# A change to a kernel

A Trainium2 kernel in raw Bass. Each change is traced through the code before it is run; then its result is given, and at the end why.

## The inputs

The reference program's inputs, by name, type and shape:

~~~text
L0_attn_hidden_states: float32 [16, 512, 256]
L0_attn_in_proj_w: float32 [1024, 256]
L0_attn_conv_w: float32 [512, 64, 4]
L0_attn_conv_b: float32 [512]
L0_attn_ln_g: float32 [512]
L0_attn_ln_b: float32 [512]
L0_attn_fc_w: float32 [256, 512]
L0_attn_fc_b: float32 [256]
L0_attn_cproj_w: float32 [512, 256]
L0_attn_cproj_b: float32 [512]
L0_attn_out_w: float32 [256, 512]
L0_ffn_wf: float32 [256, 256]
L0_ffn_uf: float32 [256, 256]
L0_ffn_bf: float32 [256]
L0_ffn_wi: float32 [256, 256]
L0_ffn_ui: float32 [256, 256]
L0_ffn_bi: float32 [256]
L0_ffn_wc: float32 [256, 256]
L0_ffn_uc: float32 [256, 256]
L0_ffn_bc: float32 [256]
L0_ffn_wo: float32 [256, 256]
L0_ffn_uo: float32 [256, 256]
L0_ffn_bo: float32 [256]
L0_ffn_in_c: float32 [256]
L0_c: float32 [16, 256]
L0_wmod: float32 [256, 1536]
L1_attn_w_qkv: float32 [256, 768]
L1_attn_w_out: float32 [256, 256]
L1_attn_head_scales: float32 [16]
L1_attn_head_dirs: float32 [16, 8]
L1_ffn_Wr: float32 [256, 8]
L1_ffn_br: float32 [8]
L1_ffn_W_up: float32 [4, 256, 682]
L1_ffn_b_up: float32 [4, 682]
L1_ffn_W_down: float32 [8, 682, 256]
L1_ffn_b_down: float32 [8, 256]
L1_c: float32 [16, 256]
L1_wmod: float32 [256, 1536]
~~~

## The kernel

This version passes the check below. Parts that the changes do not touch are left out, as marked.

~~~python
from contextlib import ExitStack
import numpy as np
import concourse.bass as bass
from concourse import mybir
F32 = mybir.dt.float32
F32R = mybir.dt.float32r
BF16 = mybir.dt.bfloat16
I32 = mybir.dt.int32
U32 = mybir.dt.uint32
ALU = mybir.AluOpType
ACT = mybir.ActivationFunctionType
AX = mybir.AxisListType
P = 128
NB = 16
T = 512
TT = T // P
D = 256
DK = D // P
NT = NB * TT
INNER = 512
IK = INNER // P
TAPS = 4
EPS = 1e-5
BANK = 512
SHIFT_A, SCALE_A, GATE_A, SHIFT_B, SCALE_B, GATE_B = 0, 2, 4, 6, 8, 10
class Signal:
    def __init__(self, ctx, nc, name, per=1, before=0):
        self.sem = ctx.enter_context(nc.semaphore(name))
        self.per, self.before = per, before
# ... lines 30 to 35 left out
def program(nc, t, out):
    with ExitStack() as outer:
        def keep(name, shape, dt=F32):
            return outer.enter_context(nc.sbuf_tensor(name, shape, dt))
        ps = outer.enter_context(nc.psum_tensor("psum", [P, 8, BANK], F32))
        mem = {
            "x": keep("x_residual", [P, NT, D]),
            "ident": keep("ident", [P, P]),
            "mod0": keep("mod0", [P, 12, NB]),
            "mod1": keep("mod1", [P, 12, NB]),
# ... lines 46 to 53 stand in the diff
        zero_semaphores(nc)
        moe_stage(nc, t, ps, mem, out)
def zero_semaphores(nc):
    used = sorted(nc.released_uncleared_semaphores)
# ... lines 58 to 213 stand in the diff
        def sb(name, shape, dt=F32):
            return ctx.enter_context(nc.sbuf_tensor(name, shape, dt))
        def pair(name, shape):
            return sb(name + "_hi", shape, F32R), sb(name + "_lo", shape, F32R)
        def signal(name, per=1, before=0):
            return Signal(ctx, nc, "mx_" + name, per, before)
        w_in = pair("w_in", [P, DK, 2 * INNER])
        w_conv = pair("w_conv", [P, IK * TAPS, P])
        w_fc = pair("w_fc", [P, IK, D])
        w_out = pair("w_out", [P, IK, D])
        w_comb = pair("w_comb", [P, DK, D])
        conv_b = sb("conv_b", [P, IK])
        neg_g = sb("neg_g", [P, DK])
        fc_bias = sb("fc_bias", [P, DK])
        gate_bias = sb("gate_bias", [P, DK, NB])
# ... lines 229 to 236 stand in the diff
        rstd = sb("rstd", [P, TT])
        xn = sb("xn", [P, TT, D])
        hT = sb("hT", [P, DK, T])
        hT_s = pair("hT", [P, DK, T])
        h_s = pair("h", [P, IK, TAPS - 1 + T])
        gate = sb("gate", [P, IK, T])
# ... lines 243 to 249 left out
        fc = hT
# ... lines 251 to 253 left out
        def bank(slot):
            return ps[:, slot % 8, :]
        pads, x_rest = signal("pads"), signal("x_loaded")
# ... lines 257 to 262 left out
        mp, ms, dv, sq = signal("mean_product"), signal("mean"), signal("dev", IK), signal("square", IK)
        vqp, vqs, vbp, sd, iv = signal("quad_product"), signal("quad"), signal("var"), signal("std"), signal("inv")
# ... lines 265 to 276 stand in the diff
                for n in range(TT):
                    last = pe.transpose(bank(LNT + f)[:, n * P:(n + 1) * P], xn[:, n, f * P:(f + 1) * P], ident[:, :])
            last.then_inc(lnt.sem, 1)
        def pe_h(pe, i, first):
            pe.wait_ge(*hTl(i, DK))
            for m in range(IK):
# ... lines 283 to 286 left out
                for k in range(DK):
                    last = product3(pe, bank(H0 + m), [w[:, k, m * P:(m + 1) * P] for w in w_in],
                                    [h[:, k, :] for h in hT_s], k == 0, k == DK - 1)
                last.then_inc(hp.sem, 1)
        def pe_gate(pe, m):
            for k in range(DK):
                last = product3(pe, bank(GATE0 + m), [w[:, k, INNER + m * P:INNER + (m + 1) * P] for w in w_in],
                                [h[:, k, :] for h in hT_s], k == 0, k == DK - 1)
# ... lines 295 to 300 stand in the diff
                    pe.wait_ge(*dl(i - 1, m))
                pe_gate(pe, m)
            if not first:
# ... lines 304 to 309 stand in the diff
                if m >= 2:
                    pe.wait_ge(*gs(i, m - 1))
                for k in range(TAPS):
                    last = product3(pe, bank(CONV + m), [w[:, m * TAPS + k, :] for w in w_conv],
                                    [h[:, m, k:k + T] for h in h_s], k == 0, k == TAPS - 1)
                last.then_inc(cp.sem, 1)
# ... lines 316 to 322 stand in the diff
                for n, part in enumerate(y_s):
# ... lines 324 to 329 stand in the diff
                                    [h[:, k, :] for h in y_s], k == 0, k == IK - 1)
                last.then_inc(fp.sem, 1)
            for m in range(DK):
                for k in range(IK):
# ... lines 334 to 339 left out
                    if m == 1 and k == 0:
                        pe.wait_ge(*vqs(i, 1))
                        pe.matmul(bank(VB), quads[:, :], quad_sum[:, :], start=True, stop=True).then_inc(vbp.sem, 1)
# ... lines 343 to 356 left out
        def pe_turn_out(pe, i):
            pe.wait_ge(*dl(i, 2))
            for n in range(TT):
                for f in range(DK):
                    last = pe.transpose(bank(OUTT + n // 2)[:, (n % 2) * D + f * P:(n % 2) * D + (f + 1) * P],
                                        delta[:, f, n * P:(n + 1) * P], ident[:, :])
                if n % 2:
# ... lines 364 to 371 stand in the diff
                body(pe, i, False, False)
            body(pe, NB - 1, False, True)
            pe_turn_out(pe, NB - 1)
# ... lines 375 to 392 left out
        def dve_hT_lo(dve, i, first):
            for f in range(DK):
                dve.wait_ge(*hTh(i, f + 1))
                dve.tensor_tensor(hT_s[1][:, f, :], hT[:, f, :], hT_s[0][:, f, :].bitcast(F32),
                                  ALU.subtract).then_inc(hTl.sem, 1)
        def dve_h_lo(dve, i, first):
            for m in range(IK):
                dve.wait_ge(*hh(i, m + 1))
                dve.tensor_tensor(h_s[1][:, m, TAPS - 1:], bank(H0 + m), h_s[0][:, m, TAPS - 1:].bitcast(F32),
                                  ALU.subtract).then_inc(hl.sem, 1)
        def dve_add(dve, i):
            for n in range(2):
                dve.wait_ge(*ot(i, n + 1))
# ... lines 406 to 418 stand in the diff
                    dve.wait_ge(*sq(i - 1, IK))
                dve.wait_ge(*cp(i, m + 1))
                dve.wait_ge(*gs(i, m + 1))
                dve.scalar_tensor_tensor(y[:, m, :], bank(CONV + m), conv_b[:, m:m + 1], gate[:, m, :],
                                         ALU.add, ALU.mult).then_inc(ys.sem, 1)
                if m:
                    dve.wait_ge(*yh(i, m))
                    dve.tensor_tensor(y_s[1][:, m - 1, :], y[:, m - 1, :], y_s[0][:, m - 1, :].bitcast(F32),
                                      ALU.subtract).then_inc(yl.sem, 1)
# ... lines 428 to 433 stand in the diff
                dve.wait_ge(*fp(i, m + 1))
# ... lines 435 to 437 left out
                dve.scalar_tensor_tensor(fc[:, m, :], mean[:, :], neg_g[:, m:m + 1], bank(FC + m),
                                         ALU.mult, ALU.add).then_inc(fc0.sem, 1)
            dve.wait_ge(*sd(i, 1))
            dve.reciprocal(inv[:, :], std[:, :]).then_inc(iv.sem, 1)
            for m in range(DK):
                dve.wait_ge(*iv(i, 1))
                dve.wait_ge(*fc0(i, m + 1))
                dve.tensor_tensor(fc[:, m, :], fc[:, m, :], inv[:, :], ALU.mult).then_inc(fc1.sem, 1)
            if not last_batch:
                dve_h_lo(dve, i + 1, False)
            for m in range(DK):
                dve.wait_ge(*fh(i, m + 1))
                dve.tensor_tensor(fc_s[1][:, m, :], fc[:, m, :], fc_s[0][:, m, :].bitcast(F32),
                                  ALU.subtract).then_inc(fl.sem, 1)
        @block.vector
# ... lines 453 to 465 stand in the diff
            dve.wait_ge(*xs(NB - 1, 2))
        def pool_rstd(pool, i):
            pool.wait_ge(*s_eps(i, 1))
            pool.tensor_tensor(rstd[:, :], var_eps[:, :], mem["neg_half"][:, :], ALU.pow).then_inc(s_pow.sem, 1)
        def pool_body(pool, i, last_batch):
            if not last_batch:
                pool_rstd(pool, i + 1)
            for m in range(IK):
                if m == 0:
                    pool.wait_ge(*ms(i, 1))
# ... lines 476 to 481 stand in the diff
            pool_body(pool, NB - 1, True)
        def act_hT(act, i, first):
            for f in range(DK):
# ... lines 485 to 487 left out
                act.activation(hT[:, f, :], bank(LNT + f), ACT.Identity,
                               bias=mod[:, SHIFT_A + f, bass.ds(i, 1)],
                               scale=mod[:, SCALE_A + f, bass.ds(i, 1)]).then_inc(hTf.sem, 1)
            for f in range(DK):
                act.wait_ge(*hTf(i, f + 1))
                act.activation(hT_s[0][:, f, :], hT[:, f, :], ACT.Copy).then_inc(hTh.sem, 1)
        def act_h_hi(act, i, first):
            for m in range(IK):
                if not first and m == 0:
# ... lines 497 to 502 stand in the diff
                    act.wait_ge(*ys(i - 1, IK))
                act.wait_ge(*gp(i, m + 1))
                act.activation(gate[:, m, :], bank(GATE0 + m), ACT.Silu).then_inc(gs.sem, 1)
# ... lines 506 to 511 stand in the diff
            act.activation(mean[:, :], bank(MEAN), ACT.Copy).then_inc(ms.sem, 1)
# ... lines 513 to 516 left out
            act.activation(quad_sum[:, :], bank(VQ), ACT.Copy).then_inc(vqs.sem, 1)
            act.wait_ge(*vbp(i, 1))
            act.activation(std[:, :], bank(VB), ACT.Sqrt, bias=mem["eps_col"][:, 0:1]).then_inc(sd.sem, 1)
            for m in range(DK):
                act.wait_ge(*fc1(i, m + 1))
                act.activation(fc[:, m, :], fc[:, m, :], ACT.Silu, bias=fc_bias[:, m:m + 1]).then_inc(fa.sem, 1)
            for m in range(DK):
# ... lines 524 to 526 left out
                act.activation(fc_s[0][:, m, :], fc[:, m, :], ACT.Copy).then_inc(fh.sem, 1)
            if not last_batch:
                act_h_hi(act, i + 1, False)
            for m in range(DK):
                act.wait_ge(*op(i, m + 1))
                act.nop(nofuse=True)
                act.activation(delta[:, m, :], bank(OUT + m), ACT.Identity,
                               bias=gate_bias[:, m, bass.ds(i, 1)],
# ... lines 535 to 542 stand in the diff
            act_body(act, NB - 1, False, True)
def recurrent_stage(nc, t, ps, mem):
    x, ident, mod = mem["x"], mem["ident"], mem["mod0"]
    STEPS = NB
    with ExitStack() as ctx:
        def sb(name, shape, dt=F32):
            return ctx.enter_context(nc.sbuf_tensor("rc_" + name, shape, dt))
# ... lines 550 to 561 left out
        with ExitStack() as ctx_w:
            full = [ctx_w.enter_context(nc.sbuf_tensor(f"rc_full{n}", [P, DK, D], F32)) for n in range(4)]
            in_c = ctx_w.enter_context(nc.sbuf_tensor("rc_in_c", [P, DK], F32))
            loaded = [ctx_w.enter_context(nc.semaphore(f"rc_loaded{n}")) for n in range(len(names))]
            small, hi, lo, start = (ctx_w.enter_context(nc.semaphore("rcw_" + n)) for n in ("small", "hi", "lo", "start"))
# ... lines 567 to 580 left out
                def _(act):
                    for n, name in enumerate(names):
                        act.wait_ge(loaded[n], 16)
                        act.activation(w[name][0][:, :, :], full[n % len(full)][:, :, :], ACT.Copy).then_inc(hi, 1)
                @block.vector
                def _(dve):
                    dve.wait_ge(small, 5 * 16)
                    dve.tensor_copy(c[:, :, :], in_c[:, :].unsqueeze(2).to_broadcast([P, DK, T])).then_inc(start, 1)
                    for n, name in enumerate(names):
                        dve.wait_ge(hi, n + 1)
                        dve.tensor_tensor(w[name][1][:, :, :], full[n % len(full)][:, :, :],
                                          w[name][0][:, :, :].bitcast(F32), ALU.subtract).then_inc(lo, 1)
                    dve.wait_ge(start, 1)
                    dve.wait_ge(lo, len(names))
        with ExitStack() as ctx:
# ... lines 596 to 603 left out
            gates = [sb2(ctx, nc, f"rc_gate_{n}", [P, DK, T]) for n in ("forget", "input", "new")]
# ... lines 605 to 615 left out
            def bank(slot):
                return ps[:, slot, :]
# ... lines 618 to 709 left out
            def _(dve):
                dve_layer_norm(dve, 0, True)
                dve_c_lo(dve, -1)
                dve_hT_lo(dve, 0)
                dve_layer_norm(dve, 1, False)
                with dve.Fori(0, STEPS - 2) as i:
                    dve_step(dve, i, False)
                    dve_layer_norm(dve, i + 2, False)
                dve_step(dve, STEPS - 2, False)
                dve_step(dve, STEPS - 1, True)
            def pool_rstd(pool, i):
                pool.wait_ge(*s_eps(i, 1))
                pool.tensor_tensor(rstd[:, :], var_eps[:, :], mem["neg_half"][:, :], ALU.pow).then_inc(s_pow.sem, 1)
# ... lines 723 to 728 left out
            def _(pool):
                pool_rstd(pool, 0)
                pool_rstd(pool, 1)
                with pool.Fori(0, STEPS - 2) as i:
                    pool_new(pool, i)
                    pool_rstd(pool, i + 2)
                pool_new(pool, STEPS - 2)
                pool_new(pool, STEPS - 1)
# ... lines 737 to 770 left out
            def _(act):
                act_c_hi(act, -1)
                act_hT(act, 0)
                act_out(act, 0)
                with act.Fori(0, STEPS - 1) as i:
                    act_step(act, i, False)
                act_step(act, STEPS - 1, True)
                act.wait_ge(*cop(0, 1))
                act.activation(out_c[:, :, :], ps[:, SIDE:SIDE + 2, :], ACT.Copy).then_inc(coe.sem, 1)
                act.wait_ge(*coe(0, 1))
# ... lines 781 to 788 stand in the diff
                    if not first:
                        pool.wait_ge(*th(i - 1, u + 1))
                    pool.tensor_tensor(z[u][:, :, :], out_x[:, :, bass.ds((2 * i + u) * T, T)], out_c[:, :, :],
                                       ALU.add).then_inc(zs.sem, 1)
                step(0, 0, True)
                step(0, 1, True)
                with pool.Fori(1, NB // 2) as i:
# ... lines 796 to 804 left out
            def _(act):
                def step(i, u, first):
# ... lines 807 to 822 left out
            def _(pe):
                def step(i, u, first):
                    pe.wait_ge(*sc(i, u + 1))
                    if not first:
                        pe.wait_ge(*ad(i - 1, u + 1))
                    for n in range(TT):
                        for f in range(DK):
# ... lines 830 to 840 stand in the diff
                    for u in range(2):
                        dve.wait_ge(*tu(i, u + 1))
# ... lines 843 to 848 stand in the diff
HEADS = 16
HD = 16
GROUP = 4
NG = HEADS // GROUP
# ... lines 853 to 856 left out
LOADS = ((0, (0, 3), slice(0, 1)), (0, (3, 5), slice(1, 2)), (0, (5, 6), slice(2, 3)),
# ... lines 858 to 860 left out
def attention_weights(nc, t, ps, mem, wq, wk, wv, wo, ident_b, mask_q, mask_k):
    with ExitStack() as ctx:
        def sb(name, shape, dt=F32):
            return ctx.enter_context(nc.sbuf_tensor("aw_" + name, shape, dt))
        def sem(name):
            return ctx.enter_context(nc.semaphore("aw_" + name))
        f_qT, f_q = sb("qT", [P, DK, D]), sb("q", [P, DK, D])
        f_k, f_v, f_o = sb("k", [P, DK, D]), sb("v", [P, DK, D]), sb("o", [P, DK, D])
        dirs, sdirs, scales = sb("dirs", [HEADS, D]), sb("sdirs", [HEADS, D]), sb("scales", [HEADS, 1])
        form = sb("form", [P, DK, D])
        masks = sb("masks", [P, 2, P])
        small, big, fold, prod, hi, lo, const = (sem(n) for n in ("small", "big", "fold", "prod", "hi", "lo", "const"))
        block = ctx.enter_context(nc.Block())
        @block.sync
        def _(sp):
            sp.dma_start(dirs[:, :], t["head_dirs"]).then_inc(small, 16)
            sp.dma_start(scales[:, :], t["head_scales"]).then_inc(small, 16)
            sp.dma_start(f_qT[:, :, :], t["wqT"].rearrange("(k p) n -> p k n", p=P)).then_inc(small, 16)
            for n, f in enumerate((f_k, f_v)):
                sp.dma_start(f[:, :, :], t["w_qkv"][:, (n + 1) * D:(n + 2) * D].rearrange(
                    "(k p) n -> p k n", p=P)).then_inc(big, 16)
            sp.dma_start(f_o[:, :, :], t["w_out1"].rearrange("(k p) n -> p k n", p=P)).then_inc(big, 16)
            sp.dma_start(masks[:, :, :], t["masks"].rearrange("n p m -> p n m")).then_inc(big, 16)
# ... lines 884 to 892 left out
                dve.scalar_tensor_tensor(d, mem["ident"][:, :], ATT_SCALE, d, ALU.mult, ALU.add).then_inc(fold, 1)
# ... lines 894 to 896 left out
            dve.tensor_copy(ident_b[:, :], mem["ident"][:, :]).then_inc(const, 1)
# ... lines 898 to 905 left out
        def _(act):
            for n, (f, w) in enumerate(((f_q, wq), (f_k, wk), (f_v, wv), (f_o, wo))):
                if n == 0:
                    act.wait_ge(fold, 5)
                if n == 1:
                    act.wait_ge(big, 64)
                act.activation(w[0][:, :, :], f[:, :, :], ACT.Copy).then_inc(hi, 1)
# ... lines 913 to 925 left out
def attention_stage(nc, t, ps, mem):
    x, ident, mod = mem["x"], mem["ident"], mem["mod1"]
    with ExitStack() as ctx:
        def sb(name, shape, dt=F32):
            return ctx.enter_context(nc.sbuf_tensor("at_" + name, shape, dt))
# ... lines 931 to 957 left out
        def bank(n):
            return ps[:, n, :]
# ... lines 960 to 963 left out
        ST_PLACE = {0: (0, 0), 1: (1, 0), 3: (1, 384), 2: (2, 0)}
# ... lines 965 to 972 left out
        loaded = [signal(f"loaded{g}", 16 * len(LOADS)) for g in range(NG)]
# ... lines 974 to 979 left out
        block = ctx.enter_context(nc.Block())
# ... lines 981 to 996 left out
        def pe_scores(pe, b, h, f, first):
# ... lines 998 to 1003 left out
            for kt in ((0,), (1, 3), (2,))[f]:
                bk, col = ST_PLACE[kt]
# ... lines 1006 to 1177 left out
        def dve_norm(dve, b, first=False):
# ... lines 1179 to 1198 left out
        def dve_neg_max(dve, b, g, first=False):
# ... lines 1200 to 1384 left out
            pool.tensor_tensor(rstd[:, :], var_eps[:, :], mem["neg_half"][:, :], ALU.pow).then_inc(s_pow.sem, 1)
# ... lines 1386 to 1391 left out
        def _(pool):
            pool_rstd(pool, 0)
            pool_rstd(pool, 1)
            pool_qk3(pool, 0)
            with pool.Fori(0, NB - 2) as i:
                pool_qk3(pool, i + 1)
                pool_rstd(pool, i + 2)
            pool_qk3(pool, NB - 1)
# ... lines 1400 to 1438 left out
        def _(sp):
            sp_store(sp, 0, 0)
            sp_store(sp, 0, 1)
            for g in range(NG):
                sp_load(sp, 0, g)
            sp_row(sp, 0, 0)
            with sp.Fori(0, NB - 1) as i:
                sp_batch(sp, i, False)
            sp_batch(sp, NB - 1, True)
# ... lines 1448 to 1452 left out
FK = -(-FF // P)
PER_GROUP = 2
# ... lines 1455 to 1458 left out
def router_stage(nc, t, ps, mem, rows_dram, logits):
    x, ident, mod = mem["x"], mem["ident"], mem["mod1"]
    with ExitStack() as ctx:
        def sb(name, shape, dt=F32):
            return ctx.enter_context(nc.sbuf_tensor("ro_" + name, shape, dt))
# ... lines 1464 to 1466 left out
        ones = sb("ones", [P, P])
# ... lines 1468 to 1473 left out
        small, filled = signal("small"), signal("ones")
# ... lines 1475 to 1480 left out
        block = ctx.enter_context(nc.Block())
# ... lines 1482 to 1593 left out
                pool.tensor_tensor(rstd[u][:, :], var_eps[u][:, :], mem["neg_half"][:, :], ALU.pow
                                   ).then_inc(s_pow.sem, 1)
# ... lines 1596 to 1610 left out
            def modulate(b, u, first):
                act.wait_ge(*lnt(b, 1))
                if not first:
                    act.wait_ge(*bp(b - 2, 1))
                act.nop(nofuse=True)
                for f in range(DK):
                    last = act.activation(hT[u][:, f, :], ps[:, 4 * u + f, :], ACT.Identity,
                                          bias=mod[:, SHIFT_B + f, bass.ds(b, 1)],
                                          scale=mod[:, SCALE_B + f, bass.ds(b, 1)])
                last.then_inc(hTf.sem, 1)
# ... lines 1621 to 1642 left out
    ident = mem["ident"]
    with ExitStack() as ctx:
        def sb(name, shape, dt=F32):
            return ctx.enter_context(nc.sbuf_tensor("ch_" + name, shape, dt))
        def sem(name):
            return ctx.enter_context(nc.semaphore("ch_" + name))
# ... lines 1649 to 1653 left out
        thr, cand, step = sb("thr", [P, 1], I32), sb("cand", [P, 3], I32), sb("step", [P, 1], I32)
        reached, n_reached = sb("reached", [P, 3]), sb("n_reached", [P, 1])
        same, before = sb("same", [P, P]), sb("before", [P, P])
# ... lines 1657 to 1659 left out
        ones = sb("ones", [P, T])
# ... lines 1661 to 1675 left out
        consts, s, e1, turned, cnt, counted, made, took, done = (sem(n) for n in (
            "consts", "steps", "exp", "turned", "count", "counted", "made", "took", "done"))
        m_sems = [sem(f"match{j}") for j in range(TT)]
        u_sems = [sem(f"used{j}") for j in range(TT)]
        stored, sums = sem("stored"), sem("sums_started")
        tested = sem("tested")
        block = ctx.enter_context(nc.Block())
# ... lines 1683 to 1703 left out
        def _(act):
            act.wait_ge(s, 2)
            act.activation(prob[:, :, :], prob[:, :, :], ACT.Exp).then_inc(e1, 1)
# ... lines 1707 to 1849 left out
    ident = mem["ident"]
    PER_LOOP = PER_GROUP * CHUNKS
    with ExitStack() as ctx:
        def sb(name, shape, dt=F32):
            return ctx.enter_context(nc.sbuf_tensor("ex_" + name, shape, dt))
# ... lines 1855 to 1870 left out
        small = signal("small")
# ... lines 1872 to 1878 left out
        block = ctx.enter_context(nc.Block())
# ... lines 1880 to 1912 left out
        def _(sp):
            sp.dma_start(b_up[:, :, :], t["b_up"]).then_inc(small.sem, 16)
            sp.dma_start(b_down[:, :, :], t["b_down"].partition_broadcast(P)).then_inc(small.sem, 16)
            with sp.Fori(1, GROUPS) as g:
                sp.wait_ge(*ul(g - 1, 1))
                load_up(sp, t, staging, g)
                for e in range(PER_GROUP):
                    sp.wait_ge(*dlo(g - 1, e + 1))
                    load_down(sp, t, staging, g, e)
# ... lines 1922 to 2078 left out
def moe_stage(nc, t, ps, mem, out):
    rows_dram = nc.dram_tensor("token_rows", (NB * T, ROW), F32, kind="Internal").ap()
    with ExitStack() as ctx:
        index = ctx.enter_context(nc.sbuf_tensor("slot_tokens", [P, EXPERTS, SLOTS], I32))
        staging = {
            "f_up": ctx.enter_context(nc.sbuf_tensor("w_up_loaded", [P, DK, FK * P], F32)),
            "f_down": [ctx.enter_context(nc.sbuf_tensor(f"w_down_loaded{e}", [P, FK, D], F32)) for e in range(PER_GROUP)],
# ... lines 2086 to 2106 left out
    quads = np.zeros((P, P), np.float32)
# ... lines 2108 to 2120 left out
    before = same & (row < col_no)
# ... lines 2122 to 2135 left out
        "before": before.astype(np.float32), "iota": np.tile(np.arange(P, dtype=np.float32), (P, 1)),
# ... lines 2137 to 2152 left out
~~~

## The check

Each version is built for the chip and then run in the instruction-level simulator with its race detector on. The run must end, and the outputs must be finite and agree with the reference within bounds. A version can fail by a data race, a semaphore race, a deadlock, NaN or inf, wrong values, a read of memory that it has not written, or a refusal by the build. The simulator fills memory that was never written with NaN and refuses most reads of bytes that still belong to an earlier tile. The race detector takes semaphore waits and drains, with what follows from them, as order. Queue order serves between TensorE's matmuls and transposes, except in the row-tile case below; on another engine it does not order a compute instruction's write after an earlier compute instruction's read, whatever the distance. It also counts as data races, when nothing orders them, two engines on one PSUM bank and 32-partition quadrant, reads included; two matmuls from different row tiles of one tiling mode into one bank and quadrant; and two Pool instructions in which different Q7 cores both read or both write the same 16 partitions, the cores being counted from each operand's start partition. A wait on an engine's compute instruction covers its earlier compute instructions. Most reads of SBUF or PSUM bytes last written under another tensor's name are refused, padding included.

## Change 1, to the kernel above

~~~diff
--- before.py
+++ after.py
@@ -46,8 +46,8 @@
             "neg_half": keep("neg_half", [P, TT]),
             "eps_col": keep("eps_col", [P, 1]),
             "silu_c1": keep("silu_c1", [P, DK, NB]),
+            "sign": keep("sign", [P, 2, DK, NB]),
         }
-        modulation_stage(nc, t, ps, mem)
         mixer_stage(nc, t, ps, mem)
         recurrent_stage(nc, t, ps, mem)
         attention_stage(nc, t, ps, mem)
@@ -58,156 +58,19 @@
     assert used == list(range(used[0], used[-1] + 1))
     nc.gpsimd.sem_clear(range(used[0], used[-1] + 1))
     nc.all_engine_barrier()
-def modulation_stage(nc, t, ps, mem):
-    with ExitStack() as ctx:
-        def sb(name, shape, dt=F32):
-            return ctx.enter_context(nc.sbuf_tensor(name, shape, dt))
-        def sem(name):
-            return ctx.enter_context(nc.semaphore(name))
-        cT = [sb(f"cT{l}", [P, DK, NB]) for l in range(2)]
-        silu_c = [sb("silu_c0", [P, DK, NB]), mem["silu_c1"]]
-        wmod = [sb(f"wmod{l}", [P, DK, 6 * D]) for l in range(2)]
-        sign = sb("sign", [P, 2, DK, NB])
-        mod = [mem["mod0"], mem["mod1"]]
-        wmod_in, ident_in = [sem(f"md_wmod{l}") for l in range(2)], sem("md_ident")
-        loaded, consts, silu_done, mod_done, raw, signed = (
-            sem(n) for n in ("md_loaded", "md_consts", "md_silu", "md_product", "md_raw", "md_signed"))
-        block = ctx.enter_context(nc.Block())
-        @block.sync
-        def _(sp):
-            for l in range(2):
-                sp.dma_start(cT[l][:, :, :], t[f"L{l}_cT"].rearrange("(k p) b -> p k b", p=P)).then_inc(loaded, 16)
-            for l in range(2):
-                sp.dma_start(wmod[l][:, :, :], t[f"L{l}_wmod"].rearrange("(k p) n -> p k n", p=P)
-                             ).then_inc(wmod_in[l], 16)
-            sp.dma_start(mem["ident"][:, :], t["ident"]).then_inc(ident_in, 16)
-            sp.wait_ge(ident_in, 16)
-        @block.scalar
-        def _(act):
-            act.wait_ge(loaded, 2 * 16)
-            for l in range(2):
-                act.activation(silu_c[l][:, :, :], cT[l][:, :, :], ACT.Silu).then_inc(silu_done, 1)
-        @block.tensor
-        def _(pe):
-            for l in range(2):
-                pe.wait_ge(silu_done, l + 1)
-                pe.wait_ge(wmod_in[l], 16)
-                for j in range(12):
-                    for k in range(DK):
-                        last = pe.matmul(ps[:, l, j * NB:(j + 1) * NB], wmod[l][:, k, j * P:(j + 1) * P],
-                                         silu_c[l][:, k, :], start=(k == 0), stop=(k == DK - 1))
-                last.then_inc(mod_done, 1)
-        @block.vector
-        def _(dve):
-            dve.memset(mem["neg_half"][:, :], -0.5).then_inc(consts, 1)
-            dve.memset(mem["eps_col"][:, :], EPS).then_inc(consts, 1)
-            for l in range(2):
-                table = mod[l]
-                dve.wait_ge(mod_done, l + 1)
-                dve.tensor_copy(table[:, :, :], ps[:, l, 0:12 * NB].rearrange("p (j b) -> p j b", b=NB)).then_inc(raw, 1)
-                dve.wait_ge(raw, 3 * l + 1)
-                for j in (SCALE_A, SCALE_B):
-                    dve.tensor_scalar(table[:, j:j + 2, :], table[:, j:j + 2, :], 1.0, None, ALU.add).then_inc(raw, 1)
-                for n, j in enumerate((GATE_A, GATE_B)):
-                    gate = table[:, j:j + 2, :]
-                    dve.tensor_scalar(sign[:, n], gate, 0.0, 2.0, ALU.is_ge, ALU.mult).then_inc(signed, 1)
-                    dve.wait_ge(signed, 8 * l + 4 * n + 1)
-                    dve.tensor_scalar(sign[:, n], sign[:, n], -1.0, None, ALU.add).then_inc(signed, 1)
-                    dve.wait_ge(signed, 8 * l + 4 * n + 2)
-                    dve.tensor_tensor(gate, gate, sign[:, n], ALU.mult).then_inc(signed, 1)
-                    dve.wait_ge(signed, 8 * l + 4 * n + 3)
-                    dve.scalar_tensor_tensor(gate, gate, 0.25, sign[:, n], ALU.max, ALU.mult).then_inc(signed, 1)
-                dve.wait_ge(raw, 3 * l + 3)
-                dve.wait_ge(signed, 8 * l + 8)
-def mixer_weights(nc, t, ps, mem, w_in, w_conv, w_fc, w_out, w_comb, conv_b, neg_g, fc_bias, gate_bias, ones,
-                  ones32, quads):
-    with ExitStack() as ctx:
-        def sb(name, shape, dt=F32):
-            return ctx.enter_context(nc.sbuf_tensor("mw_" + name, shape, dt))
-        def sem(name):
-            return ctx.enter_context(nc.semaphore("mw_" + name))
-        f_in = sb("in", [P, DK, 2 * INNER])
-        f_conv = sb("conv", [P, IK * TAPS, P])
-        f_fc = sb("fc", [P, IK, D])
-        f_fcg = sb("fcg", [P, IK, D])
-        f_out = sb("out", [P, IK, D])
-        f_cproj = sb("cproj", [P, IK, D])
-        f_comb = sb("comb", [P, DK, D])
-        cols = sb("cols", [P, 4, IK])
-        fc_b = sb("fc_b", [P, DK])
-        out_b = sb("out_b", [P, DK])
-        one = sb("one", [P, 1])
-        x_in, big, small = sem("x"), sem("big"), sem("small")
-        scaled, consts, folded, hi, comb = (sem(n) for n in ("scaled", "consts", "folded", "hi", "comb"))
-        block = ctx.enter_context(nc.Block())
-        @block.sync
-        def _(sp):
-            sp.dma_start(mem["x"][:, 0:TT, :], t["x"][0].rearrange("(n p) d -> p n d", p=P)).then_inc(x_in, 16)
-            sp.dma_start(f_cproj[:, :, :], t["cproj_w"].rearrange("(k p) n -> p k n", p=P)).then_inc(small, 16)
-            sp.dma_start(f_out[:, :, :], t["out_wT"].rearrange("(k p) n -> p k n", p=P)).then_inc(small, 16)
-            sp.dma_start(f_fc[:, :, :], t["fc_wT"].rearrange("(k p) n -> p k n", p=P)).then_inc(small, 16)
-            for n, name in enumerate(("ln_g", "ln_b", "cproj_b", "conv_b")):
-                sp.dma_start(cols[:, n, :], t[name]).then_inc(small, 16)
-            sp.dma_start(fc_b[:, :], t["fc_b"]).then_inc(small, 16)
-            sp.dma_start(quads[:, :], t["quads"]).then_inc(small, 16)
-            sp.dma_start(f_in[:, :, :], t["in_wT"].rearrange("(k p) n -> p k n", p=P)).then_inc(big, 16)
-            sp.dma_start(f_conv[:, :, :], t["conv_blocks"].rearrange("n p m -> p n m")).then_inc(big, 16)
-            sp.dma_start(mem["x"][:, TT:2 * TT, :], t["x"][1].rearrange("(n p) d -> p n d", p=P)).then_inc(x_in, 16)
-            sp.wait_ge(x_in, 32)
-        @block.vector
-        def _(dve):
-            dve.memset(one[:, :], 1.0).then_inc(consts, 1)
-            dve.memset(ones32[:, :], 1.0 / INNER).then_inc(consts, 1)
-            dve.wait_ge(consts, 2)
-            dve.tensor_scalar(ones[:, :], one[:, 0:1].to_broadcast([P, P]), 1.0 / INNER, None, ALU.mult).then_inc(consts, 1)
-            dve.wait_ge(small, 9 * 16)
-            for k in range(IK):
-                dve.tensor_scalar(f_fcg[:, k, :], f_fc[:, k, :], cols[:, 0, k:k + 1], None, ALU.mult).then_inc(scaled, 1)
-            dve.tensor_copy(conv_b[:, :], cols[:, 3, :]).then_inc(consts, 1)
-            dve.wait_ge(folded, 1)
-            dve.tensor_scalar(neg_g[:, :], ps[:, 2, 0:DK], -1.0, None, ALU.mult).then_inc(comb, 1)
-            dve.tensor_tensor(fc_bias[:, :], ps[:, 3, 0:DK], fc_b[:, :], ALU.add).then_inc(comb, 1)
-            dve.tensor_copy(out_b[:, :], ps[:, 4, 0:DK]).then_inc(comb, 1)
-            dve.tensor_copy(f_comb[:, :, :], ps[:, 0, :].rearrange("p (k n) -> p k n", k=DK)).then_inc(comb, 1)
-            dve.wait_ge(comb, 3)
-            for m in range(DK):
-                dve.tensor_scalar(gate_bias[:, m, :], mem["mod0"][:, GATE_A + m, :], out_b[:, m:m + 1], None,
-                                  ALU.mult).then_inc(comb, 1)
-            for n, (f, w) in enumerate(((f_in, w_in), (f_conv, w_conv), (f_out, w_out), (f_fcg, w_fc),
-                                        (f_comb, w_comb))):
-                dve.wait_ge(hi, n + 1)
-                dve.tensor_tensor(w[1][:, :, :], f[:, :, :], w[0][:, :, :].bitcast(F32), ALU.subtract).then_inc(consts, 1)
-            dve.wait_ge(consts, 9)
-            dve.wait_ge(comb, 6)
-        @block.scalar
-        def _(act):
-            for n, (f, w) in enumerate(((f_in, w_in), (f_conv, w_conv), (f_out, w_out), (f_fcg, w_fc),
-                                        (f_comb, w_comb))):
-                if n < 2:
-                    act.wait_ge(big, 32)
-                elif n == 2:
-                    act.wait_ge(small, 9 * 16)
-                elif n == 3:
-                    act.wait_ge(scaled, IK)
-                else:
-                    act.wait_ge(comb, 4)
-                act.activation(w[0][:, :, :], f[:, :, :], ACT.Copy).then_inc(hi, 1)
-        @block.tensor
-        def _(pe):
-            pe.wait_ge(small, 9 * 16)
-            for m in range(DK):
-                for k in range(IK):
-                    pe.matmul(ps[:, 0, m * D:(m + 1) * D], f_cproj[:, k, m * P:(m + 1) * P], f_out[:, k, :],
-                              start=(k == 0), stop=(k == IK - 1))
-            pe.wait_ge(scaled, IK)
-            pe.wait_ge(consts, 3)
-            for bank, w, col in ((2, f_fcg, None), (3, f_fc, 1), (4, f_out, 2)):
-                for m in range(DK):
-                    for k in range(IK):
-                        last = pe.matmul(ps[:, bank, m:m + 1], w[:, k, m * P:(m + 1) * P],
-                                         one[:, :] if col is None else cols[:, col, k:k + 1],
-                                         start=(k == 0), stop=(k == IK - 1))
-            last.then_inc(folded, 1)
+def finish_modulation(dve, table, sign, ready, scaled, signed, scales, gates):
+    dve.wait_ge(*ready)
+    for j in scales:
+        dve.tensor_scalar(table[:, j:j + 2, :], table[:, j:j + 2, :], 1.0, None, ALU.add).then_inc(scaled, 1)
+    for n, j in enumerate(gates):
+        gate = table[:, j:j + 2, :]
+        dve.tensor_scalar(sign[:, n], gate, 0.0, 2.0, ALU.is_ge, ALU.mult).then_inc(signed, 1)
+        dve.wait_ge(signed, 4 * n + 1)
+        dve.tensor_scalar(sign[:, n], sign[:, n], -1.0, None, ALU.add).then_inc(signed, 1)
+        dve.wait_ge(signed, 4 * n + 2)
+        dve.tensor_tensor(gate, gate, sign[:, n], ALU.mult).then_inc(signed, 1)
+        dve.wait_ge(signed, 4 * n + 3)
+        dve.scalar_tensor_tensor(gate, gate, 0.25, sign[:, n], ALU.max, ALU.mult).then_inc(signed, 1)
 def mixer_stage(nc, t, ps, mem):
     x, ident, mod = mem["x"], mem["ident"], mem["mod0"]
     with ExitStack() as ctx:
@@ -229,8 +92,6 @@
         ones = sb("ones", [P, P], F32R)
         ones32 = sb("ones32", [P, 32])
         quads = sb("quads", [P, P])
-        mixer_weights(nc, t, ps, mem, w_in, w_conv, w_fc, w_out, w_comb, conv_b, neg_g, fc_bias, gate_bias,
-                      ones, ones32, quads)
         stats = sb("stats", [P, TT, 6])
         moments = sb("moments", [P, TT, 2])
         var_eps = sb("var_eps", [P, TT])
@@ -265,12 +126,82 @@
         fp, fc0, fc1 = signal("fc_product", DK), signal("fc_centred", DK), signal("fc_scaled", DK)
         fa, fh, fl = signal("fc_silu", DK), signal("fc_hi", DK), signal("fc_lo", DK)
         op, dl, ot, xs = signal("out_product", DK), signal("delta", DK), signal("out_turned", 2), signal("x_added", 2)
+        EARLY = 4
+        spare = x[:, EARLY * TT:NT, :].rearrange("p n d -> p (n d)")
+        taken = [0]
+        def stage(a, n):
+            taken[0] += a * n
+            return spare[:, taken[0] - a * n:taken[0]].rearrange("p (a n) -> p a n", a=a)
+        f_in, f_conv = stage(DK, 2 * INNER), stage(IK * TAPS, P)
+        f_fc, f_fcg, f_out, f_cproj = (stage(IK, D) for _ in range(4))
+        f_comb, wmod = stage(DK, D), stage(DK, 6 * D)
+        cT = [sb(f"cT{l}", [P, DK, NB]) for l in range(2)]
+        silu_c = [sb("silu_c0", [P, DK, NB]), mem["silu_c1"]]
+        cols = sb("cols", [P, 4, IK])
+        fc_b, out_b, one = sb("fc_b", [P, DK]), sb("out_b", [P, DK]), sb("one", [P, 1])
+        MOD_BANK, SUM_BANK, COMB_BANK = 7, 4, 5
+        MOD_A = 4
+        def sem(name):
+            return ctx.enter_context(nc.semaphore("mw_" + name))
+        c_in, wmod_in, ident_in, x0_in, x_in = sem("c"), [sem("wmod_a"), sem("wmod_b")], sem("ident"), sem("x0"), sem("x")
+        w_in_in, conv_in, small = [sem("in_h"), sem("in_gate")], sem("conv"), sem("small")
+        consts, silu_done, mod_done = sem("consts"), sem("silu"), sem("mod_product")
+        raw, mod_scaled, signed = sem("mod_raw"), sem("mod_scaled"), sem("mod_signed")
+        hi, lo, scaled, folded, comb, conv_ready = (sem(n) for n in ("hi", "lo", "scaled", "folded", "comb", "conv_b"))
+        IN_H, IN_GATE = slice(0, INNER), slice(INNER, 2 * INNER)
+        PIECES = ((f_in[:, :, IN_H], [w[:, :, IN_H] for w in w_in]), (f_in[:, :, IN_GATE], [w[:, :, IN_GATE] for w in w_in]),
+                  (f_conv, [w[:, :, :] for w in w_conv]), (f_out, [w[:, :, :] for w in w_out]),
+                  (f_fcg, [w[:, :, :] for w in w_fc]), (f_comb, [w[:, :, :] for w in w_comb]))
+        H_W, GATE_W, CONV_W, OUT_W, FC_W, COMB_W = range(6)
         block = ctx.enter_context(nc.Block())
         @block.sync
         def _(sp):
-            for b in range(2, NB):
+            def load_x(b, done):
                 sp.dma_start(x[:, b * TT:(b + 1) * TT, :],
-                             t["x"][b].rearrange("(n p) d -> p n d", p=P)).then_inc(x_rest.sem, 16)
+                             t["x"][b].rearrange("(n p) d -> p n d", p=P)).then_inc(done, 16)
+            w_mod, w_in_f = (t[n].rearrange("(k p) n -> p k n", p=P) for n in ("L0_wmod", "in_wT"))
+            for l in range(2):
+                sp.dma_start(cT[l][:, :, :], t[f"L{l}_cT"].rearrange("(k p) b -> p k b", p=P)).then_inc(c_in, 16)
+            sp.dma_start(wmod[:, :, 0:MOD_A * P], w_mod[:, :, 0:MOD_A * P]).then_inc(wmod_in[0], 16)
+            load_x(0, x0_in)
+            sp.dma_start(mem["ident"][:, :], t["ident"]).then_inc(ident_in, 16)
+            for part, cut in enumerate((IN_H, IN_GATE)):
+                sp.dma_start(f_in[:, :, cut], w_in_f[:, :, cut]).then_inc(w_in_in[part], 16)
+            sp.dma_start(f_conv, t["conv_blocks"].rearrange("n p m -> p n m")).then_inc(conv_in, 16)
+            for f, name in ((f_cproj, "cproj_w"), (f_out, "out_wT"), (f_fc, "fc_wT")):
+                sp.dma_start(f, t[name].rearrange("(k p) n -> p k n", p=P)).then_inc(small, 16)
+            for n, name in enumerate(("ln_g", "ln_b", "cproj_b", "conv_b")):
+                sp.dma_start(cols[:, n, :], t[name]).then_inc(small, 16)
+            sp.dma_start(fc_b[:, :], t["fc_b"]).then_inc(small, 16)
+            sp.dma_start(quads[:, :], t["quads"]).then_inc(small, 16)
+            sp.dma_start(wmod[:, :, MOD_A * P:], w_mod[:, :, MOD_A * P:]).then_inc(wmod_in[1], 16)
+            for b in range(1, EARLY):
+                load_x(b, x_in)
+            sp.wait_ge(folded, 1)
+            sp.wait_ge(mod_done, 2)
+            sp.wait_ge(lo, len(PIECES))
+            for b in range(EARLY, NB):
+                load_x(b, x_rest.sem)
+        def pe_modulate(pe, js, bank_no, first):
+            for j in js:
+                for k in range(DK):
+                    last = pe.matmul(ps[:, bank_no, (1 + j) * NB:(2 + j) * NB], wmod[:, k, j * P:(j + 1) * P],
+                                     silu_c[0][:, k, :], start=(k == 0), stop=(k == DK - 1))
+            last.then_inc(mod_done, 1)
+        def pe_fold(pe):
+            pe.wait_ge(small, 9 * 16)
+            for m in range(DK):
+                for k in range(IK):
+                    pe.matmul(bank(COMB_BANK)[:, m * D:(m + 1) * D], f_cproj[:, k, m * P:(m + 1) * P], f_out[:, k, :],
+                              start=(k == 0), stop=(k == IK - 1))
+            pe.wait_ge(scaled, IK)
+            for n, (w, col) in enumerate(((f_fcg, None), (f_fc, 1), (f_out, 2))):
+                for m in range(DK):
+                    for k in range(IK):
+                        last = pe.matmul(bank(SUM_BANK)[:, n * DK + m:n * DK + m + 1], w[:, k, m * P:(m + 1) * P],
+                                         one[:, :] if col is None else cols[:, col, k:k + 1],
+                                         start=(k == 0), stop=(k == IK - 1))
+            last.then_inc(folded, 1)
         def pe_turn_ln(pe, i):
             pe.wait_ge(*s_xn(i, TT))
             for f in range(DK):
@@ -295,6 +226,8 @@
             last.then_inc(gp.sem, 1)
         def body(pe, i, first, last_batch):
             for m in range(1, IK):
+                if m == 1 and first:
+                    pe.wait_ge(lo, GATE_W + 1)
                 if m == 3:
                     pe.wait_ge(*hl(i, 1))
                 elif not first:
@@ -304,6 +237,8 @@
                 pe.wait_ge(*hl(i, 3))
                 pe_turn_out(pe, i - 1)
             pe.wait_ge(*hl(i, 4))
+            if first:
+                pe.wait_ge(lo, CONV_W + 1)
             for m in range(IK):
                 if m == 1 and not first:
                     pe.wait_ge(*vqs(i - 1, 1))
@@ -316,7 +251,13 @@
             if not last_batch:
                 pe.wait_ge(*gs(i, 4))
                 pe_turn_ln(pe, i + 1)
-            if not first:
+            if first:
+                pe_fold(pe)
+                pe.wait_ge(wmod_in[1], 16)
+                pe_modulate(pe, range(MOD_A, 12), SUM_BANK, False)
+                pe.wait_ge(comb, 3)
+                pe.wait_ge(raw, 2)
+            else:
                 pe.wait_ge(*xs(i - 1, 2))
             for k in range(IK):
                 pe.wait_ge(*yl(i, k + 1))
@@ -324,6 +265,9 @@
                     last = pe.matmul(bank(MEAN), ones[:, :], part[:, k, :], start=(k == 0 and n == 0),
                                      stop=(k == IK - 1 and n == 1))
             last.then_inc(mp.sem, 1)
+            if first:
+                pe.wait_ge(comb, 4)
+                pe.wait_ge(lo, COMB_W + 1)
             for m in range(DK):
                 for k in range(IK):
                     last = product3(pe, bank(FC + m), [w[:, k, m * P:(m + 1) * P] for w in w_fc],
@@ -364,8 +308,14 @@
                     last.then_inc(ot.sem, 1)
         @block.tensor
         def _(pe):
+            pe.wait_ge(silu_done, 1)
+            pe.wait_ge(wmod_in[0], 16)
+            pe_modulate(pe, range(MOD_A), MOD_BANK, True)
+            pe.wait_ge(ident_in, 16)
             pe_turn_ln(pe, 0)
+            pe.wait_ge(lo, H_W + 1)
             pe_h(pe, 0, True)
+            pe.wait_ge(lo, GATE_W + 1)
             pe_gate(pe, 0)
             body(pe, 0, True, False)
             with pe.Fori(1, NB - 1) as i:
@@ -406,13 +356,45 @@
                 tiles = x[:, bass.ds(i * TT + 2 * n, 2), :]
                 dve.tensor_tensor(tiles, tiles, bank(OUTT + n).rearrange("p (a d) -> p a d", a=2),
                                   ALU.add).then_inc(xs.sem, 1)
+        def dve_lo(dve, n):
+            f, w = PIECES[n]
+            dve.wait_ge(hi, n + 1)
+            dve.tensor_tensor(w[1], f, w[0].bitcast(F32), ALU.subtract).then_inc(lo, 1)
+        def dve_scale_fc(dve):
+            dve.wait_ge(small, 9 * 16)
+            for k in range(IK):
+                dve.tensor_scalar(f_fcg[:, k, :], f_fc[:, k, :], cols[:, 0, k:k + 1], None, ALU.mult).then_inc(scaled, 1)
+            dve.tensor_copy(conv_b[:, :], cols[:, 3, :]).then_inc(conv_ready, 1)
+            dve.wait_ge(conv_ready, 1)
+        def dve_fold(dve):
+            sums = bank(SUM_BANK)
+            dve.wait_ge(mod_done, 2)
+            dve.tensor_scalar(neg_g[:, :], sums[:, 0:DK], -1.0, None, ALU.mult).then_inc(comb, 1)
+            dve.tensor_tensor(fc_bias[:, :], sums[:, DK:2 * DK], fc_b[:, :], ALU.add).then_inc(comb, 1)
+            dve.tensor_copy(out_b[:, :], sums[:, 2 * DK:3 * DK]).then_inc(comb, 1)
+            dve.tensor_copy(f_comb, bank(COMB_BANK).rearrange("p (k n) -> p k n", k=DK)).then_inc(comb, 1)
+            dve.tensor_copy(mod[:, MOD_A:, :], sums[:, (1 + MOD_A) * NB:13 * NB].rearrange(
+                "p (j b) -> p j b", b=NB)).then_inc(raw, 1)
+            for n in (OUT_W, FC_W, COMB_W):
+                dve_lo(dve, n)
+            finish_modulation(dve, mod, mem["sign"], (raw, 2), mod_scaled, signed, (SCALE_B,), (GATE_A, GATE_B))
+            dve.wait_ge(comb, 4)
+            dve.wait_ge(signed, 8)
+            for m in range(DK):
+                dve.tensor_scalar(gate_bias[:, m, :], mod[:, GATE_A + m, :], out_b[:, m:m + 1], None,
+                                  ALU.mult).then_inc(comb, 1)
+            dve.wait_ge(mod_scaled, 2)
         def dve_body(dve, i, first, last_batch):
             if not last_batch:
+                if first:
+                    dve.wait_ge(x_in, 16 * (EARLY - 1))
                 dve_stats(dve, i + 1)
             if not first:
                 dve_add(dve, i - 1)
             if not last_batch:
                 dve_norm(dve, i + 1, False)
+            if first:
+                dve_scale_fc(dve)
             for m in range(IK):
                 if m == 0 and not first:
                     dve.wait_ge(*op(i - 1, DK))
@@ -428,6 +410,8 @@
             dve.wait_ge(*yh(i, IK))
             dve.tensor_tensor(y_s[1][:, IK - 1, :], y[:, IK - 1, :], y_s[0][:, IK - 1, :].bitcast(F32),
                               ALU.subtract).then_inc(yl.sem, 1)
+            if first:
+                dve_fold(dve)
             if not last_batch:
                 dve_hT_lo(dve, i + 1, False)
             for m in range(DK):
@@ -453,13 +437,31 @@
         def _(dve):
             for part in h_s:
                 dve.memset(part[:, :, 0:TAPS - 1].bitcast(U32), 0).then_inc(pads.sem, 1)
+            dve.memset(mem["neg_half"][:, :], -0.5).then_inc(consts, 1)
+            dve.memset(mem["eps_col"][:, :], EPS).then_inc(consts, 1)
+            dve.memset(one[:, :], 1.0).then_inc(consts, 1)
+            dve.memset(ones32[:, :], 1.0 / INNER).then_inc(consts, 1)
+            dve.wait_ge(consts, 4)
+            dve.tensor_scalar(ones[:, :], one[:, 0:1].to_broadcast([P, P]), 1.0 / INNER, None, ALU.mult).then_inc(consts, 1)
+            dve.wait_ge(mod_done, 1)
+            dve.tensor_copy(mod[:, 0:MOD_A, :], bank(MOD_BANK)[:, NB:(1 + MOD_A) * NB].rearrange(
+                "p (j b) -> p j b", b=NB)).then_inc(raw, 1)
+            dve.wait_ge(raw, 1)
+            dve.tensor_scalar(mod[:, SCALE_A:SCALE_A + 2, :], mod[:, SCALE_A:SCALE_A + 2, :], 1.0, None,
+                              ALU.add).then_inc(mod_scaled, 1)
+            dve.wait_ge(x0_in, 16)
             dve_stats(dve, 0)
             dve_norm(dve, 0, True)
+            dve_lo(dve, H_W)
             dve_hT_lo(dve, 0, True)
+            dve_lo(dve, GATE_W)
             dve_h_lo(dve, 0, True)
+            dve_lo(dve, CONV_W)
             dve_body(dve, 0, True, False)
-            dve.wait_ge(x_rest.sem, 16 * (NB - 2))
-            with dve.Fori(1, NB - 1) as i:
+            for b in range(1, EARLY - 1):
+                dve_body(dve, b, False, False)
+            dve.wait_ge(x_rest.sem, 16 * (NB - EARLY))
+            with dve.Fori(EARLY - 1, NB - 1) as i:
                 dve_body(dve, i, False, False)
             dve_body(dve, NB - 1, False, True)
             dve_add(dve, NB - 1)
@@ -476,6 +478,7 @@
                 pool.tensor_tensor(dev[:, m, :], y[:, m, :], mean[:, :], ALU.subtract).then_inc(dv.sem, 1)
         @block.gpsimd
         def _(pool):
+            pool.wait_ge(consts, 4)
             pool_rstd(pool, 0)
             with pool.Fori(0, NB - 1) as i:
                 pool_body(pool, i, False)
@@ -497,6 +500,9 @@
                     act.wait_ge(*cp(i - 1, IK))
                 act.wait_ge(*hp(i, m + 1))
                 act.activation(h_s[0][:, m, TAPS - 1:], bank(H0 + m), ACT.Copy).then_inc(hh.sem, 1)
+        def act_hi(act, n):
+            f, w = PIECES[n]
+            act.activation(w[0], f, ACT.Copy).then_inc(hi, 1)
         def act_body(act, i, first, last_batch):
             for m in range(IK):
                 if m == 0 and not first:
@@ -506,6 +512,12 @@
             for m in range(IK):
                 act.wait_ge(*ys(i, m + 1))
                 act.activation(y_s[0][:, m, :], y[:, m, :], ACT.Copy).then_inc(yh.sem, 1)
+            if first:
+                act_hi(act, OUT_W)
+                act.wait_ge(scaled, IK)
+                act_hi(act, FC_W)
+                act.wait_ge(comb, 4)
+                act_hi(act, COMB_W)
             if not last_batch:
                 act_hT(act, i + 1, False)
             act.wait_ge(*mp(i, 1))
@@ -535,8 +547,20 @@
                                scale=mod[:, GATE_A + m, bass.ds(i, 1)]).then_inc(dl.sem, 1)
         @block.scalar
         def _(act):
+            act.wait_ge(c_in, 2 * 16)
+            for l in range(2):
+                act.activation(silu_c[l][:, :, :], cT[l][:, :, :], ACT.Silu).then_inc(silu_done, 1)
+            act.wait_ge(w_in_in[0], 16)
+            act_hi(act, H_W)
+            act.wait_ge(mod_scaled, 1)
             act_hT(act, 0, True)
+            act.wait_ge(w_in_in[1], 16)
+            act_hi(act, GATE_W)
+            act.wait_ge(conv_in, 16)
+            act_hi(act, CONV_W)
             act_h_hi(act, 0, True)
+            act.wait_ge(consts, 5)
+            act.wait_ge(small, 9 * 16)
             act_body(act, 0, True, False)
             with act.Fori(1, NB - 1) as i:
                 act_body(act, i, False, False)
@@ -781,8 +805,15 @@
         with ExitStack() as ctx:
             z = [sb2(ctx, nc, f"rt_z{n}", [P, DK, T]) for n in range(2)]
             d = [sb2(ctx, nc, f"rt_d{n}", [P, DK, T]) for n in range(2)]
+            wmod = sb2(ctx, nc, "rt_wmod", [P, DK, 6 * D])
             zs, th, sc, tu, ad = (Signal(ctx, nc, "rt_" + n, 2) for n in ("sum", "tanh", "gated", "turned", "added"))
+            wmod_in, mod_done, raw, mod_scaled, signed = (ctx.enter_context(nc.semaphore("rt_" + n)) for n in (
+                "wmod", "mod_product", "mod_raw", "mod_scaled", "mod_signed"))
+            MOD_BANK = 4
             block = ctx.enter_context(nc.Block())
+            @block.sync
+            def _(sp):
+                sp.dma_start(wmod[:, :, :], t["L1_wmod"].rearrange("(k p) n -> p k n", p=P)).then_inc(wmod_in, 16)
             @block.gpsimd
             def _(pool):
                 def step(i, u, first):
@@ -830,11 +861,19 @@
                             last = pe.transpose(ps[:, 2 * u + n // 2, (n % 2) * D + f * P:(n % 2) * D + (f + 1) * P],
                                                 d[u][:, f, n * P:(n + 1) * P], ident[:, :])
                     last.then_inc(tu.sem, 1)
-                for u in range(2):
-                    step(0, u, True)
-                with pe.Fori(1, NB // 2) as i:
+                def modulate(j):
+                    for k in range(DK):
+                        last = pe.matmul(ps[:, MOD_BANK, j * NB:(j + 1) * NB], wmod[:, k, j * P:(j + 1) * P],
+                                         mem["silu_c1"][:, k, :], start=(k == 0), stop=(k == DK - 1))
+                    if j == 11:
+                        last.then_inc(mod_done, 1)
+                for i in range(NB // 2):
+                    if i == NB // 2 - 6:
+                        pe.wait_ge(wmod_in, 16)
                     for u in range(2):
-                        step(i, u, False)
+                        step(i, u, i == 0)
+                        if i >= NB // 2 - 6:
+                            modulate(2 * (i - NB // 2 + 6) + u)
             @block.vector
             def _(dve):
                 with dve.Fori(0, NB // 2) as i:
@@ -843,6 +882,13 @@
                         tiles = x[:, bass.ds((2 * i + u) * TT, TT), :]
                         dve.tensor_tensor(tiles, tiles, ps[:, 2 * u:2 * u + 2, :].rearrange(
                             "p k (a d) -> p (k a) d", a=2), ALU.add).then_inc(ad.sem, 1)
+                dve.wait_ge(mod_done, 1)
+                dve.tensor_copy(mem["mod1"][:, :, :], ps[:, MOD_BANK, 0:12 * NB].rearrange("p (j b) -> p j b", b=NB)
+                                ).then_inc(raw, 1)
+                finish_modulation(dve, mem["mod1"], mem["sign"], (raw, 1), mod_scaled, signed, (SCALE_A, SCALE_B),
+                                  (GATE_A, GATE_B))
+                dve.wait_ge(mod_scaled, 2)
+                dve.wait_ge(signed, 8)
                 dve.wait_ge(*ad(NB // 2 - 1, 2))
 def sb2(ctx, nc, name, shape, dt=F32):
     return ctx.enter_context(nc.sbuf_tensor(name, shape, dt))
~~~

### Trace

1. Hunks in order.
- `mem` gains `sign`; the `modulation_stage` call goes.
- `modulation_stage` and `mixer_weights` are removed; `finish_modulation` is added.
- The `mixer_weights` call goes.
- Weights are staged in `spare` (x tiles 16 to 63); new `mw_` semaphores; banks 7, 4, 5; new SP load order; `pe_modulate`, `pe_fold`.
- PE `body` gains `lo` waits and, on batch 0, the fold and the second modulation; PE prologue.
- DVE gains `dve_lo`, `dve_scale_fc`, `dve_fold`, constants, and unrolled batches 1 and 2.
- Pool waits on `consts`.
- ACT gains `act_hi` and a prologue.
- The recurrent tail computes `mod1` in bank 4.

2. Staging space. `spare` holds 48 × 256 = 12288 floats. Taken: 2048 + 2048 + 4 × 1024 + 512 + 3072 = 11776, which fits. All accesses use the tensor `x`, so no name changes. `rt_wmod` adds 12 KiB; the stage total cannot be formed from the printed lines.

3. Do the loads of batches 4 to 15 overwrite live staging? SP waits `folded` 1 (PE reads of `f_cproj`, `f_out`, `f_fc`, `f_fcg`), `mod_done` 2 (`wmod`) and `lo` 6. Each `dve_lo` follows `hi`, so the ACT reads are covered, and the sixth `lo` covers earlier DVE accesses. DVE touches batch 4 first in `dve_body(3)`, behind `x_rest` 16 × 12 = 192. Batches 1 to 3 are behind `x_in` 48, the full count. Closed.

4. Counts. `small`: 3 + 4 + 1 + 1 = 9 DMAs, matching 144. `hi` and `lo` both run H, GATE, CONV, OUT, FC, COMB, values 1 to 6. `comb` gets 4 then 2 from DVE alone. `raw` reaches 2, `mod_scaled` 2, `signed` 8. `consts` reaches 5. `mw_` semaphore names do not repeat within the stage. Every semaphore with several DMAs is waited at its full count.

5. Cycles on batch 0. PE waits `comb` 3 and `raw` 2 after the second `pe_modulate`. `dve_fold` needs `mod_done` 2 and, before it, `yh(0, 4)`, which rests on `cp`, issued earlier on PE, and on ACT's `gs`. ACT waits `comb` 4, which DVE gives before `dve_lo(OUT_W)`. `dve_lo(COMB_W)` waits `hi` 6, which follows. `act_hT(1)` then feeds `dve_hT_lo(1)`. `scaled` comes before the `ys` loop, behind `dve_norm(1)`, whose waits are left out. No cycle shows in the printed lines.

6. SUM_BANK columns. The fold writes columns 0 to 5; the modulation for j = 4 writes 80 to 95, for j = 11 writes 192 to 207. The read `(1 + MOD_A) * NB:13 * NB` is 80 to 207, eight rows, matching `mod[:, 4:, :]`. Groups run one after another, and the Trainium skill, "PSUM — Partial Sum Buffer", states that a first matmul clears written-bits but not data, so finished sums stay. In bank 7, j = 0 to 3 fills 16 to 79 and the copy reads `NB:5 * NB`. The indices agree.

7. Bank 7 against later users. The constants LNT, H0, GATE0, CONV, MEAN are left out. `pe_turn_ln(0)` waits `s_xn(0, TT)`, a DVE step after the bank 7 copy, so every later PE write is ordered behind that read.

8. Banks 4 and 5 in `pe_fold`. Before it PE has waited `gs(0, 4)`, which covers all earlier ACT reads, `hl(0, 4)` and `s_xn(1, TT)`; `scaled` 4 comes inside it, ahead of the `SUM_BANK` writes only. None of these covers the DVE reads `bank(CONV + m)` that raise `ys`, since `dve_scale_fc` runs before them; nor ACT's read of `bank(LNT + f)` for batch 1, which comes after `comb` 4. If CONV or LNT slots fall on 4 or 5 there is a conflict. The passing code offers a bound: at this point batches after the first wait `xs(i - 1, 2)` before writing MEAN and FC, and the new waits `comb` 3, `raw` 2 and `comb` 4 stand in the same role, which fits MEAN and FC reusing these banks. The slot numbers themselves are left out.

9. Same-engine reads on DVE. `conv_b` is closed by `wait_ge(conv_ready, 1)`. `f_comb` is read in `dve_lo(COMB_W)` after `hi` 6, which follows `comb` 4. `f_fcg` is read after `hi` 5, behind `scaled`. `out_b` is behind `comb` 4. `neg_g` is covered by that wait too. The gates wait `(raw, 2)` and the `signed` chain; `sign[:, 0]` and `sign[:, 1]` are disjoint. `gate_bias` reads GATE_A behind `signed` 8.

10. `gate_bias` and `mod` gates on ACT. Nobody waits `comb` 6. ACT reads them after `fc1(0, …)`, a later DVE increment, which covers the earlier DVE writes. `fc_bias` is covered likewise. `act_hT(0)` waits `mod_scaled` 1 for rows 0 to 3. `eps_col` is behind `consts` 5.

11. Constants on PE. `one` and `ones` are read after `lo` or `scaled` waits, later DVE instructions than their writes. `ones32` likewise; `quads` and `cols` are behind `small`. `ident` is behind `ident_in`. `w_out`, `w_fc`, `w_comb` are behind `lo` 6. `neg_half` on Pool is behind `consts` 4. The pads of `h_s` are covered by `hl`.

12. `silu_c[1]` raises `silu_done` to 2 with no waiter, but later ACT increments such as `hi` are waited and cover it, and it is read only in a later stage.

13. Operands. `wmod`, `silu_c` and the staged weights are all fp32, views keep the partition in dim 0. `pe_modulate` has an unused `first`, which is harmless. fp32 matmuls of one column existed before in the same shape and write element-aligned fp32 columns.

14. Unrolled batches 1 and 2. `dve_body` receives plain integers where it had a loop register; `bass.ds(i * TT + 2 * n, 2)` already takes the integer `NB - 1` in `dve_add`. `Fori(3, 15)` then batch 15 completes 16 bodies. A left-out wait inside `dve_stats` cannot be checked.

15. Recurrent tail. For i = 2, u = 0 j is 0; for i = 7, u = 1 j is 11, raising `mod_done`. `wmod_in` is waited at i = 2. Transposes use banks 0 to 3, so bank 4 is apart from the DVE adds. DVE reads bank 4 after `mod_done`, the last PE instruction. A previous ACT reader of bank 4 in the earlier block is ordered, since PE waits `sc`, a later ACT step. `sign` was last used a stage earlier. Outside `finish_modulation`, `mod1` is first read in `attention_stage`, after the closing waits.

16. Weighing. Counts agree, no printed cycle exists, and each printed read has its wait. The riskiest new access is `pe_fold` and `pe_modulate` writing banks 4 and 5 during batch 0; their readers are closed by `dve.wait_ge(mod_done, 2)` and their reuse by `pe.wait_ge(raw, 2)` and `pe.wait_ge(comb, 4)`, while the overlap with CONV and LNT rests on lines left out. The version is forecast to pass, with a bank race as the most likely alternative.

Verdict before the run: it passes the check (chance of passing: 62 in 100).

### Result

The version passed the check. It also gave the right result on a Trainium2 chip.

## Why change 1 passed

A near version failed with a data race:

~~~text
PsumBankConflict: PSUM bank conflict (core 0): DVE READ(psum) and the earlier PE WRITE(psum) both use PSUM bank 4, partitions 0-31, and nothing orders them: the earlier instruction is PE instruction #161 and engine DVE is only synchronized with PE instructions through #152.
Prior Instruction I-269 :  PE Matmult out=[dt.float32@psum_set+2192:[[4096, 128], [1, 16]]] in=[dt.float32@silu_c0_set:[[32, 128], [1, 16]], dt.float32@x_residual_set+13824:[[16384, 128], [1, 128]]] start_tensor_calc=True stop_tensor_calc=False tile_size=(128, 128) tile_position=(0, 0) 
[cut]
~~~

From that version to this one:

~~~diff
--- before.py
+++ after.py
@@ -369,10 +369,9 @@
         def dve_fold(dve):
             sums = bank(SUM_BANK)
-            dve.wait_ge(folded, 1)
+            dve.wait_ge(mod_done, 2)
             dve.tensor_scalar(neg_g[:, :], sums[:, 0:DK], -1.0, None, ALU.mult).then_inc(comb, 1)
             dve.tensor_tensor(fc_bias[:, :], sums[:, DK:2 * DK], fc_b[:, :], ALU.add).then_inc(comb, 1)
             dve.tensor_copy(out_b[:, :], sums[:, 2 * DK:3 * DK]).then_inc(comb, 1)
             dve.tensor_copy(f_comb, bank(COMB_BANK).rearrange("p (k n) -> p k n", k=DK)).then_inc(comb, 1)
-            dve.wait_ge(mod_done, 2)
             dve.tensor_copy(mod[:, MOD_A:, :], sums[:, (1 + MOD_A) * NB:13 * NB].rearrange(
                 "p (j b) -> p j b", b=NB)).then_inc(raw, 1)
~~~

The easiest place to break was bank 4 on batch 0. `pe_fold` puts its sums in columns 0 to 5 of `SUM_BANK` and raises `folded`. `pe_modulate(pe, range(MOD_A, 12), SUM_BANK, False)` then writes columns 80 to 207 of the same bank. `dve.wait_ge(mod_done, 2)` at the head of `dve_fold` holds every DVE read of `sums` until the last of those matmuls is done.

The near version waited only for `folded` 1 before reading `sums[:, 0:DK]`. The message names I-269, 16 columns at `psum_set+2192` = 4 × 512 + 144, that is (1 + j) × 16 with j = 8, with `start_tensor_calc=True`. Its weights at `x_residual_set+13824` are 4096 + 8704 + 8 × 128, the `wmod` block for j = 8. PE #161 lies nine after #152, which fits the fold's last matmul followed by j = 4 to 7 at two matmuls each. The DVE side is cut; it is likely one of the three reads of columns 0 to 5.

The columns are disjoint, but the check counts two engines on one bank and quadrant as a race. The Trainium skill, "PSUM — Partial Sum Buffer", states the same for the chip: disjoint columns of one bank still collide, and readers mostly get wrong data. The near version on a chip: not run.

The trace in hindsight. Step 16 decided it, naming `dve.wait_ge(mod_done, 2)` as the line that closes the readers of banks 4 and 5; the near version has that line only after the reads of columns 0 to 5, and fails. Step 6 checked the columns and written-bits of bank 4 but did not test the bank rule for the fold sums. Steps 5, 7, 8 and 14 rested on left-out lines. Step 8's reading that MEAN and FC reuse these banks was a guess and stays unconfirmed. The pass settles that `pe_fold` meets no unordered CONV or LNT access for the simulator's detector, that batch 0 has no cycle, and that `rt_wmod` fits.

To carry over. When a change packs several results into one PSUM bank, check that a reader of any columns is ordered against every matmul that writes that bank and quadrant, not only after the matmul that produced its own columns: for instance it waits for the last of them, or the later ones wait for it.
